# A change to a kernel

A Trainium2 kernel in raw Bass. Each change is traced through the code before it is run; then its result is given, and at the end why.

## The inputs

From the reference program:

~~~python
kernel_name = 'mk_flamingo_gated_d1_seqx_r4_45ef9e'
~~~

The reference program's inputs, by name, type and shape:

~~~text
x: float32 [4, 512, 512]
ctx_1024: float32 [4, 512, 256]
g_xattn: float32 [1]
g_ffn: float32 [1]
L0_xattn_in_proj_w: float32 [512, 256]
L0_xattn_conv_w: float32 [512, 1, 4]
L0_xattn_conv_b: float32 [512]
L0_xattn_x_proj_w: float32 [48, 512]
L0_xattn_dt_proj_w: float32 [512, 16]
L0_xattn_dt_proj_b: float32 [512]
L0_xattn_A_log: float32 [512, 16]
L0_xattn_D: float32 [512]
L0_ffn_w1: float32 [2048, 512]
L0_ffn_w2: float32 [2048, 512]
L0_ffn_w3: float32 [512, 2048]
~~~

## The kernel

This version passes the check below. Parts that the changes do not touch are left out, as marked.

~~~python
from contextlib import ExitStack
import concourse.bass as bass
from concourse import mybir
from concourse.alu_op_type import AluOpType as ALU
ACT = mybir.ActivationFunctionType
AX = mybir.AxisListType
F32 = mybir.dt.float32
BF16 = mybir.dt.bfloat16
U8 = mybir.dt.uint8
P = 128
NB, L, DM = 4, 512, 512
DC = 256
NS, RANK = 16, 16
NE = DM // P
KC = DC // P
FF = 2048
KF = FF // P
NCH = FF // 512
TAPS = 4
WCOLS = DM * FF // P
GN = 2
STEPS = NS // GN
NH = 4
MAGIC = 12582912.0
SMALL_E = 0.015625
POOL_M1 = (3, 4, 6, 7)
class Line:
    def __init__(self, sem, book, name):
        self.sem, self.marks, self.per = sem, book.setdefault(name, {}), book.get(name + " per turn", 1)
        self.book, self.name = book, name
        self.base = self.n = 0
    def turn(self, index):
        self.base, self.n = index * self.per, 0
        return self
    def did(self, ins, mark=None):
        ins.then_inc(self.sem, 1)
        self.n += 1
        if mark is not None:
            self.marks[mark] = self.n
        self.book[self.name + " per turn"] = max(self.n, self.book.get(self.name + " per turn", 0))
    def own(self, eng):
        eng.wait_ge(self.sem, self.base + self.n)
    def need(self, eng, mark, index):
        eng.wait_ge(self.sem, index * self.per + self.marks.get(mark, 1))
class Chain:
    def __init__(self, lines):
        self.lines = lines
    def need(self, eng, mark, index):
        for ln in self.lines:
            if mark in ln.marks:
                return ln.need(eng, mark, index)
def build(nc, book, x, ctx_t, in_w, xp_w, dt_w, weights, consts, out):
    u_dram = nc.dram_tensor("u_scratch", [NB, P, NE, L], F32).ap()
    dt_dram = nc.dram_tensor("dt_scratch", [NB, P, NE, L], F32).ap()
    du_dram = nc.dram_tensor("du_scratch", [NB, P, NE, L], F32).ap()
    bc_dram = nc.dram_tensor("bc_scratch", [NB, 2 * NS, L], F32).ap()
    with ExitStack() as ctx:
        def sb(name, shape, dt=F32):
            return ctx.enter_context(nc.sbuf_tensor(name, shape, dt))
        def sem(name):
            return ctx.enter_context(nc.semaphore(name))
        def line(name):
            return Line(sem("s_" + name), book, name)
        def chain(engine):
            return Chain([line(f"mlp{n}_{engine}") for n in range(3)])
        wq = sb("wq", [P, 3, WCOLS], BF16)
        arena = sb("arena", [P, 38912])
        cst = sb("cst", [P, 96])
# ... lines 69 to 72 left out
        xres = sb("xres", [P, 2, 512])
        banks = [ctx.enter_context(nc.psum_tensor(f"bank{i}", [P, 512], F32)) for i in range(8)]
        def view(at, *shape):
            n = 1
            for m in shape:
                n *= m
            v = arena[:, at:at + n]
            if len(shape) == 2:
                v = v.rearrange("p (a b) -> p a b", a=shape[0])
            if len(shape) == 3:
                v = v.rearrange("p (a b c) -> p a b c", a=shape[0], b=shape[1])
            return v
# ... lines 85 to 93 left out
        th = [view(33280, 512), view(33792, 512)]
# ... lines 95 to 98 left out
        xin = view(36864, NE, L)
        raw = view(0, 2, WCOLS)
        ctx_sb = view(16384, KC, L)
        ipw = view(17408, KC, DM)
        u2 = view(18432, 2, NE, L)
        dts = view(22528, NE, L)
        dus = view(24576, NE, L)
        ee = view(26624, NE, L)
        ln = view(28672, NE, L)
        poly = view(30720, NE, L)
        mask = view(32768, 512).bitcast(U8).rearrange("p (a b) -> p a b", a=NE)
        xpad = [view(33280, 516), view(33796, 516)]
        acc = [view(34312, 512), view(34824, 512)]
        xd = view(35336, 512)
        dtw = view(35848, DM)
        xpw = view(36360, NE, RANK + 2 * NS)
        cw = cst[:, 0:16].rearrange("p (e k) -> p e k", e=NE)
        cb, dtb, dskip = cst[:, 16:20], cst[:, 20:24], cst[:, 24:28]
        a_neg = cst[:, 28:92].rearrange("p (e n) -> p e n", e=NE)
        gates = cst[:, 92:94]
        col = iter(range(256))
        def small(n=1):
            a = next(col)
            for _ in range(n - 1):
                next(col)
            return sm[:, a:a + n]
        one, magic, nhalf = small(), small(), small(16)
        wsum, wabs, wmean, winv = small(8), small(), small(3), small()
        bn6 = small(24).rearrange("p (a b) -> p a b", a=4)
        mv4 = small(8).rearrange("p (a b) -> p a b", a=4)
        xmv = small(32).rearrange("p (a b) -> p a b", a=16)
        rstd, zbias, rstd_h, zbias_h = small(16), small(16), small(16), small(16)
        gx_h, m1d, m2d, g3d = small(), small(), small(), small()
        st6, mv, am, v1, cfac, amx, ri, cs, sa, sbv, sah, kk, k2 = (
            small(6), small(2), small(), small(), small(), small(), small(), small(), small(), small(),
# ... lines 134 to 136 left out
        d_cst, d_ctx, d_w, d_x = sem("d_cst"), sem("d_ctx"), sem("d_w"), sem("d_x")
        d_bw, d_uw, d_dtw, d_duw = sem("d_bw"), sem("d_uw"), sem("d_dtw"), sem("d_duw")
        d_bc = [sem(f"d_bc{s}") for s in range(STEPS)]
        d_dt = sem("d_dt")
        d_u, d_xin, d_out = sem("d_u"), sem("d_xin"), sem("d_out")
        s_prep, s_prep_a, s_id, s_du, s_xst = (
            sem("s_prep"), sem("s_prep_a"), sem("s_id"), sem("s_du"), sem("s_xst"))
        FV, FA, FP = line("front_vector"), line("front_scalar"), line("front_tensor")
        GV, GA, GP, GG = line("softplus_vector"), line("softplus_scalar"), line("dt_proj_tensor"), line("softplus_pool")
        WV, WA, WP = line("weight_vector"), line("weight_scalar"), line("weight_tensor")
        s_exp, s_m1v, s_m1p, s_scan, s_m2, s_sum, s_seed = (
            sem("s_exp"), sem("s_m1v"), sem("s_m1p"), sem("s_scan"), sem("s_m2"), sem("s_sum"), sem("s_seed"))
        s_dskip, s_z, s_zz, s_g = sem("s_dskip"), sem("s_z"), sem("s_zz"), sem("s_g")
        YV, YP = line("turn_vector"), line("turn_tensor")
        MV, MA, MP, MG = chain("vector"), chain("scalar"), chain("tensor"), chain("pool")
        s_gone = sem("s_gone")
        def plain(eng):
            eng.sem_inc(s_gone, 1)
        def front_tensor(pe, b, a_half=True, b_half=True):
            if b_half:
                FA.need(pe, "xd", b - 1)
                for e in range(NE):
                    GP.did(pe.matmul(banks[3 + e][:, :], dtw[0:RANK, e * P:(e + 1) * P], xd[0:RANK, :],
                                     start=True, stop=True), f"dt{e}")
            if a_half:
                pe.wait_ge(d_ctx, 16 * (b + 1))
                for e in range(NE):
                    if e >= 2:
                        FV.need(pe, f"u{e - 2}", b)
                    for k in range(KC):
                        mm = pe.matmul(banks[e % 2][:, :], ipw[:, k, e * P:(e + 1) * P], ctx_sb[:, k, :],
                                       start=(k == 0), stop=(k == KC - 1))
                    FP.did(mm, f"in{e}")
                for e in range(NE):
                    FV.need(pe, f"u{e}", b)
                    mm = pe.matmul(banks[2][0:RANK + 2 * NS, :], xpw[:, e, :], u2[:, b & 1, e, :],
                                   start=(e == 0), stop=(e == NE - 1))
                FP.did(mm, "xp")
        def front_scalar(act, b, a_half=True, b_half=True):
            def evac(e):
                FP.need(act, f"in{e}", b)
                if e >= 2:
                    FV.need(act, f"u{e - 2}", b)
                act.activation(xpad[e % 2][:, 3:3 + L], banks[e % 2][:, :], ACT.Copy)
                FA.did(act.activation(acc[e % 2], banks[e % 2][:, :], ACT.Identity,
                                      bias=cb[:, e:e + 1], scale=cw[:, e, 3:4]), f"ev{e}")
            def tanh(e):
                FV.need(act, f"conv{e}", b)
                FA.did(act.activation(banks[e % 2][:, :], acc[e % 2], ACT.Tanh), f"th{e}")
            if a_half:
                evac(0)
                evac(1)
            if b_half:
                act.wait_ge(d_dtw, 16 * b)
                act.wait_ge(s_du, b + 1)
                for e in range(NE):
                    GP.need(act, f"dt{e}", b - 1)
                    act.activation(ee[:, e, :], banks[3 + e][:, :], ACT.Abs, bias=dtb[:, e:e + 1])
                    GA.did(act.activation(dts[:, e, :], banks[3 + e][:, :], ACT.Relu,
                                          bias=dtb[:, e:e + 1]), f"relu{e}")
            if a_half:
                tanh(0)
                evac(2)
                tanh(1)
                evac(3)
            if b_half:
                GA.own(act)
                GA.did(act.activation(ee, ee, ACT.Exp, scale=-1.0), "ee")
            if a_half:
                tanh(2)
                tanh(3)
            if b_half:
                GA.own(act)
                GA.did(act.activation(ln, ee, ACT.Ln, bias=one, scale=1.0), "ln")
            if a_half:
                FP.need(act, "xp", b)
                act.wait_ge(d_bw, 16 * (b + 1))
                FA.did(act.activation(xd[0:RANK + 2 * NS, :], banks[2][0:RANK + 2 * NS, :], ACT.Copy), "xd")
        def front_vector_a(v, b):
            def conv(e):
                FA.need(v, f"ev{e}", b)
                for k in (2, 1, 0):
                    if k < 2:
                        FV.own(v)
                    FV.did(v.scalar_tensor_tensor(out=acc[e % 2], in0=xpad[e % 2][:, k:k + L],
                                                  scalar=cw[:, e, k:k + 1], in1=acc[e % 2],
                                                  op0=ALU.mult, op1=ALU.add), f"conv{e}")
            def silu(e):
                FA.need(v, f"th{e}", b)
                if e == 0:
                    v.wait_ge(d_uw, 16 * (b + 2))
                    v.wait_ge(s_du, b + 1)
                FV.did(v.scalar_tensor_tensor(out=u2[:, b & 1, e, :], in0=banks[e % 2][:, :], scalar=1.0,
                                              in1=acc[e % 2], op0=ALU.add, op1=ALU.mult), f"u{e}")
            conv(0)
            conv(1)
            silu(0)
            conv(2)
            silu(1)
            conv(3)
            silu(2)
            silu(3)
            v.wait_ge(d_x, 16 * (b + 1))
            for e in range(NE):
                FV.did(v.bn_stats(bn6[:, e, :], xin[:, e, :]))
            FV.own(v)
            plain(v)
            for e in range(NE):
                FV.did(v.bn_aggr(mv4[:, e, :], bn6[:, e, :]))
            FV.own(v)
            v.tensor_copy(xmv[:, bass.ds(4 * b, 4), :], mv4).then_inc(s_xst, 1)
        def front_vector_b(v, b):
            GA.need(v, "ee", b)
            GV.did(v.tensor_scalar(mask, ee, SMALL_E, None, ALU.is_lt))
            GA.need(v, "ln", b)
            GG.need(v, "poly", b)
            GV.own(v)
            plain(v)
            GV.did(v.copy_predicated(ln, mask, poly))
            GV.own(v)
            GV.did(v.tensor_tensor(dts, dts, ln, ALU.add), "dt")
        def front_pool_b(g, b):
            GA.need(g, "ee", b)
            plain(g)
            GG.did(g.tensor_scalar(poly, ee, 1.0 / 3.0, -0.5, ALU.mult, ALU.add))
            GG.own(g)
            GG.did(g.tensor_tensor(poly, poly, ee, ALU.mult))
            GG.own(g)
            plain(g)
            GG.did(g.tensor_scalar(poly, poly, 1.0, 1.0, ALU.mult, ALU.add))
            GG.own(g)
            GG.did(g.tensor_tensor(poly, poly, ee, ALU.mult), "poly")
            GV.need(g, "dt", b)
            g.wait_ge(d_duw, 16 * (b + 1))
            plain(g)
            g.tensor_tensor(dus, u2[:, b & 1, :, :], dts, ALU.mult).then_inc(s_du, 1)
        WC = WCOLS // 8
        def weight_scalar_sum(act, w):
            WA.turn(w)
            act.wait_ge(d_w, 16 * (w + 1))
            plain(act)
            for c in range(8):
                WA.did(act.activation(wq[:, w, c * WC:(c + 1) * WC], raw[:, w & 1, c * WC:(c + 1) * WC], ACT.Abs,
                                      accum_out=wsum[:, c:c + 1]), "sum")
        def weight_tensor(pe, w):
            WP.turn(w)
            WA.need(pe, "sum", w)
            WP.did(pe.matmul(banks[7][:, 0:8], ones[:, :], wsum, start=True, stop=True), "total")
        def weight_vector_mean(v, w):
            WV.turn(w)
            WP.need(v, "total", w)
            WV.did(v.reduce_sum(wabs, banks[7][:, 0:8], AX.X))
            WV.own(v)
            WV.did(v.tensor_scalar(wabs, wabs, 1.0 / (DM * FF), 1e-5, ALU.mult, ALU.max))
            WV.own(v)
            WV.did(v.tensor_copy(wmean[:, bass.ds(w, 1)], wabs))
            WV.did(v.reciprocal(winv, wabs), "inv")
        def weight_scalar_round(act, w):
            WV.need(act, "inv", w)
            plain(act)
            for c in range(4):
                s = slice(c * 2 * WC, (c + 1) * 2 * WC)
                WA.did(act.activation(raw[:, w & 1, s], raw[:, w & 1, s], ACT.Identity, bias=magic, scale=winv), f"r{c}")
        def weight_vector_clip(v, w):
            for c in range(4):
                s = slice(c * 2 * WC, (c + 1) * 2 * WC)
                WA.need(v, f"r{c}", w)
                WV.did(v.tensor_scalar(raw[:, w & 1, s], raw[:, w & 1, s], MAGIC + 1.0, MAGIC - 1.0, ALU.min, ALU.max))
                WV.own(v)
                WV.did(v.tensor_scalar(wq[:, w, s], raw[:, w & 1, s], MAGIC, None, ALU.subtract), "quant")
        def x_rows(b):
            return x[b].rearrange("(e p) f -> p e f", p=P)
        with nc.Block() as block:
            @block.sync
            def _(sp):
                for d in (d_bw, d_dtw, d_duw):
                    sp.sem_inc(d, 16)
                sp.sem_inc(d_uw, 32)
                sp.sem_inc(s_du, 2)
                sp.dma_start(cst[:, 0:94], consts).then_inc(d_cst, 16)
                sp.dma_start(ctx_sb, ctx_t[0]).then_inc(d_ctx, 16)
                sp.dma_start(ipw, in_w).then_inc(d_cst, 16)
                sp.dma_start(xpw, xp_w).then_inc(d_cst, 16)
                sp.dma_start(dtw[0:RANK, :], dt_w).then_inc(d_cst, 16)
                sp.dma_start(xin, x_rows(0)).then_inc(d_x, 16)
                sp.dma_start(raw[:, 0, :], weights[0]).then_inc(d_w, 16)
                def loads(b):
                    FP.need(sp, "in3", b)
                    sp.dma_start(ctx_sb, ctx_t[b + 1]).then_inc(d_ctx, 16)
                    sp.wait_ge(s_xst, b + 1)
                    sp.dma_start(xin, x_rows(b + 1)).then_inc(d_x, 16)
                def store_a(b):
                    FV.need(sp, "u3", b)
                    plain(sp)
                    sp.dma_start(u_dram[b], u2[:, b & 1, :, :]).then_inc(d_uw, 16)
                    FA.need(sp, "xd", b)
                    sp.dma_start(bc_dram[b], xd[RANK:RANK + 2 * NS, :]).then_inc(d_bw, 16)
                def store_b(b):
                    GV.need(sp, "dt", b)
                    sp.dma_start(dt_dram[b], dts).then_inc(d_dtw, 16)
                    sp.wait_ge(s_du, b + 3)
                    sp.dma_start(du_dram[b], dus).then_inc(d_duw, 16)
                loads(0)
                store_a(0)
                with sp.Fori(0, 2) as b:
                    WA.need(sp, "sum", b)
                    plain(sp)
                    sp.dma_start(raw[:, (b + 1) & 1, :], weights[b + 1]).then_inc(d_w, 16)
                    loads(b + 1)
                    store_a(b + 1)
                    store_b(b)
                    WV.need(sp, "quant", b)
                    plain(sp)
                store_a(3)
                store_b(2)
                store_b(3)
                sp.wait_ge(d_uw, 16 * (NB + 2))
                sp.wait_ge(d_bw, 16 * (NB + 1))
                sp.wait_ge(d_dtw, 16 * (NB + 1))
                sp.wait_ge(d_duw, 16 * (NB + 1))
            @block.gpsimd
            def _(g):
                g.memset(ident[:, :], 0.0).then_inc(s_id, 1)
                g.wait_ge(s_id, 1)
                g.affine_select(out=ident[:, :], in_=ident[:, :], compare_op=ALU.not_equal, fill=1.0,
                                base=0, pattern=[[-1, P]], channel_multiplier=1).then_inc(s_id, 1)
                with g.Fori(0, NB) as b:
                    GG.turn(b)
                    front_pool_b(g, b)
                g.wait_ge(s_xst, NB + 1)
                g.tensor_tensor(rstd, rstd_h, nhalf, ALU.pow).then_inc(s_id, 1)
                g.wait_ge(s_id, 3)
            @block.scalar
            def _(act):
                act.wait_ge(s_prep, 2)
                act.activation(a_neg, a_neg, ACT.Exp).then_inc(s_prep_a, 1)
                act.activation(gates, gates, ACT.Tanh).then_inc(s_prep_a, 1)
                FA.turn(0)
                front_scalar(act, 0, b_half=False)
                with act.Fori(0, 3) as b:
                    FA.turn(b + 1)
                    GA.turn(b)
                    WA.turn(b)
                    front_scalar(act, b + 1)
                    weight_scalar_sum(act, b)
                    weight_scalar_round(act, b)
                GA.turn(3)
                front_scalar(act, 4, a_half=False)
            @block.tensor
            def _(pe):
                pe.wait_ge(d_cst, 64)
                pe.wait_ge(s_prep, 2)
                FP.turn(0)
                front_tensor(pe, 0, b_half=False)
                with pe.Fori(0, 3) as b:
                    FP.turn(b + 1)
                    GP.turn(b)
                    front_tensor(pe, b + 1)
                    weight_tensor(pe, b)
                GP.turn(3)
                front_tensor(pe, 4, a_half=False)
            @block.vector
            def _(v):
                v.memset(one, 1.0)
                v.memset(magic, MAGIC)
                v.memset(nhalf, -0.5)
                v.memset(ones[:, :], 1.0)
                v.memset(xpad[0][:, 0:3], 0.0)
                v.memset(xpad[1][:, 0:3], 0.0).then_inc(s_prep, 1)
                v.wait_ge(d_cst, 64)
                v.tensor_scalar(cst[:, 0:20], cst[:, 0:20], 0.5, None, ALU.mult).then_inc(s_prep, 1)
                v.wait_ge(s_prep, 2)
                FV.turn(0)
                front_vector_a(v, 0)
                with v.Fori(0, 3) as b:
                    FV.turn(b + 1)
                    GV.turn(b)
                    front_vector_a(v, b + 1)
                    front_vector_b(v, b)
                    weight_vector_mean(v, b)
                    weight_vector_clip(v, b)
                v.wait_ge(s_xst, NB)
                v.tensor_scalar(rstd_h, xmv[:, :, 1], 1e-5, None, ALU.add).then_inc(s_xst, 1)
                GV.turn(3)
                front_vector_b(v, 3)
                v.wait_ge(s_prep_a, 2)
                v.tensor_scalar(a_neg, a_neg, -1.0, None, ALU.mult)
                v.tensor_scalar(gx_h, gates[:, 0:1], 0.5, None, ALU.mult)
                v.tensor_scalar(m1d, wmean[:, 0:1], 1.0 / 127.0, None, ALU.mult)
                v.tensor_scalar(m2d, wmean[:, 1:2], 1.0 / 127.0, None, ALU.mult)
                v.scalar_tensor_tensor(out=g3d, in0=wmean[:, 2:3], scalar=1.0 / 127.0, in1=gates[:, 1:2],
                                       op0=ALU.mult, op1=ALU.mult)
                v.wait_ge(s_id, 2)
                v.tensor_copy(ident_b[:, :], ident[:, :])
                v.wait_ge(s_id, 3)
                v.scalar_tensor_tensor(out=zbias, in0=xmv[:, :, 0], scalar=-1.0, in1=rstd,
                                       op0=ALU.mult, op1=ALU.mult).then_inc(s_prep, 1)
                v.wait_ge(s_prep, 3)
                v.tensor_scalar(rstd_h, rstd, 0.5, None, ALU.mult)
                v.tensor_scalar(zbias_h, zbias, 0.5, None, ALU.mult).then_inc(s_prep, 1)
                v.wait_ge(s_prep, 4)
        AHEAD_SCAN, AHEAD_SUM = 2, NH
        N_POOL, N_VEC = len(POOL_M1), STEPS - len(POOL_M1)
        bankY, bankAB, bankT, bankO, bankG = banks[0], banks[1:5], banks[5], banks[6], banks[7]
        bankTb, bankOb = bankT[:, :].bitcast(BF16), bankO[:, :].bitcast(BF16)
        def scanned(eng, k):
            eng.wait_ge(s_scan, k + 1 + AHEAD_SCAN)
        def step_scalar(act, b, q, s):
            k = 32 * b + 8 * q + s
            if s == 0:
                act.wait_ge(d_dt, 32 * (4 * b + q + 1))
                act.wait_ge(d_u, 16 * (4 * b + q + 1))
                plain(act)
                act.activation(ubuf, ubuf, ACT.Copy, scale=dskip[:, bass.ds(q, 1)]).then_inc(s_dskip, 1)
            scanned(act, k - 2)
            plain(act)
            for j in range(GN):
                ins = act.activation(dA[s % 2][:, j, 1:L], dtu[:, q & 1, 0, 1:L], ACT.Exp,
                                     scale=a_neg[:, q, s * GN + j:s * GN + j + 1])
            ins.then_inc(s_exp, 1)
        def m1(eng, b, q, s, done):
            scanned(eng, 32 * b + 8 * q + s - 2)
            if s < 2:
                eng.wait_ge(d_dt, 32 * (4 * b + q + 1))
            eng.wait_ge(d_bc[s], 32 * (b + 1))
            plain(eng)
            eng.tensor_tensor(dBu[s % 2], dtu[:, q & 1, 1, :].unsqueeze(1).to_broadcast([P, GN, L]),
                              bb[:, s * GN:(s + 1) * GN, :], ALU.mult).then_inc(done, 1)
        def step_vector(v, b, q, s):
            k = 32 * b + 8 * q + s
            if s not in POOL_M1:
                m1(v, b, q, s, s_m1v)
                v.wait_ge(s_m1v, N_VEC * (4 * b + q) + len([i for i in range(s + 1) if i not in POOL_M1]))
            else:
                v.wait_ge(s_m1p, N_POOL * (4 * b + q) + len([i for i in POOL_M1 if i <= s]))
            v.wait_ge(s_exp, k + 1)
            v.wait_ge(s_sum, k - NH + 1 + AHEAD_SUM)
            v.tensor_tensor_scan(hh[s % NH].rearrange("p a b -> p (a b)"), dA[s % 2].rearrange("p a b -> p (a b)"),
                                 dBu[s % 2].rearrange("p a b -> p (a b)"), 0.0, ALU.mult, ALU.add).then_inc(s_scan, 1)
        def step_pool(g, b, q, s):
            if s + 1 in POOL_M1:
                m1(g, b, q, s + 1, s_m1p)
            scanned(g, 32 * b + 8 * q + s)
            g.wait_ge(d_bc[s], 32 * (b + 1))
            g.tensor_tensor(hh[s % NH], hh[s % NH], cc[:, s * GN:(s + 1) * GN, :], ALU.mult).then_inc(s_m2, 1)
        def step_tensor(pe, b, q, s):
            k = 32 * b + 8 * q + s
            if s == 0:
                pe.wait_ge(s_dskip, 4 * b + q + 1)
                pe.wait_ge(s_g, 4 * b + q + 1)
                pe.matmul(bankY[:, :], ident[:, :], ubuf, start=True, stop=False).then_inc(s_seed, 1)
            pe.wait_ge(s_m2, k + 1)
            for j in range(GN):
                mm = pe.matmul(bankY[:, :], ident[:, :], hh[s % NH][:, j, :], start=False,
                               stop=(s == STEPS - 1 and j == GN - 1))
            mm.then_inc(s_sum, 1)
        def gate_scalar(act, b, q):
            act.wait_ge(d_xin, 16 * (b + 1))
            i = 4 * b + q
            act.wait_ge(s_g, i + 1)
            plain(act)
            act.activation(th[0], xin[:, q, :], ACT.Identity, bias=zbias[:, bass.ds(i, 1)],
                           scale=rstd[:, bass.ds(i, 1)])
            act.activation(th[1], xin[:, q, :], ACT.Tanh, bias=zbias_h[:, bass.ds(i, 1)],
                           scale=rstd_h[:, bass.ds(i, 1)]).then_inc(s_z, 1)
        def gate_vector(v, b, q):
            i = 4 * b + q
            v.wait_ge(s_z, i + 1)
            v.scalar_tensor_tensor(out=th[1], in0=th[1], scalar=1.0, in1=th[0],
                                   op0=ALU.add, op1=ALU.mult).then_inc(s_zz, 1)
            v.wait_ge(s_zz, i + 1)
            v.wait_ge(s_sum, 8 * i + STEPS + AHEAD_SUM)
            v.tensor_tensor(gbuf[:, q, :], bankY[:, :], th[1], ALU.mult).then_inc(s_g, 1)
        def turn_tensor(pe, b, half):
            for t in (2 * half, 2 * half + 1):
                bank = (bankG, bankO)[t % 2]
                if t >= 2:
                    YV.need(pe, f"x{t - 2}", b)
                for d in range(NE):
                    mm = pe.transpose(bank[:, d * P:(d + 1) * P], gbuf[:, d, t * P:(t + 1) * P], ident[:, :])
                YP.did(mm, f"t{t}")
        def turn_vector(v, b, half):
            for t in (2 * half, 2 * half + 1):
                YP.need(v, f"t{t}", b)
                YV.did(v.scalar_tensor_tensor(out=x2[:, t, :], in0=(bankG, bankO)[t % 2][:, :], scalar=gx_h,
                                              in1=xin[:, t, :], op0=ALU.mult, op1=ALU.add), f"x{t}")
# ... lines 523 to 525 left out
        AT_AB, AT_TH, AT_H, AT_SQ = (8, 9, 11, 12), (11, 12, 14, 15), (11, 12, 14, 15), (13, 14, 16, 17)
        def mlp_vector(v, i, q, at):
            m = MV.lines[at // STEPS]
            def did(ins, mark=None):
                m.did(ins, mark)
                m.own(v)
# ... lines 532 to 589 left out
        def mlp_pool(g, i, at):
            m = MG.lines[at // STEPS]
            if at == 5:
                MV.need(g, "v1", i)
                m.did(g.tensor_tensor(cfac, v1, nhalf[:, 0:1], ALU.pow), "cfac")
            if at == 17:
                MV.need(g, "v2", i)
                m.did(g.tensor_tensor(rh, v2, nhalf[:, 0:1], ALU.pow), "rh")
# ... lines 598 to 626 left out
        def mlp_tensor(pe, i, at, first):
# ... lines 628 to 655 left out
            if at in (20, 21):
# ... lines 657 to 660 left out
                m.did(mm, f"o{half}")
        def quarter(eng_name, eng, b, q, scan=True, gate=True, turn=False, tiles=(True, True, True)):
            i = 4 * b + q - 4
            before = (b - 1, NE - 1) if isinstance(q, int) and q == 0 else (b, q - 1)
# ... lines 665 to 669 left out
                def mlp(event, *more):
                    for age in (2, 1, 0):
                        if tiles[age]:
                            where = [] if eng_name in ("pool", "tensor") else [q if age == 0 else before[1]]
                            event(eng, i - age, *where, s + age * STEPS, *more)
# ... lines 675 to 732 left out
        with nc.Block() as block:
            @block.sync
            def _(sp):
                sp.sem_inc(d_out, 32)
                def load_dt(b, q):
                    sp.dma_start(dtu[:, q & 1, 0, :], dt_dram[b, :, q, :]).then_inc(d_dt, 16)
                    sp.dma_start(dtu[:, q & 1, 1, :], du_dram[b, :, q, :]).then_inc(d_dt, 16)
                def load_u(b, q):
                    sp.dma_start(ubuf, u_dram[b, :, q, :]).then_inc(d_u, 16)
                def load_bc(b, s):
                    for dst, row in ((bb, 0), (cc, NS)):
                        rows = bc_dram[b, row + s * GN:row + (s + 1) * GN, :]
                        sp.dma_start(dst[:, s * GN:(s + 1) * GN, :], rows.unsqueeze(0).to_broadcast([P, GN, L]))\
                            .then_inc(d_bc[s], 16)
                def load_x(b):
                    sp.dma_start(xin, x_rows(b)).then_inc(d_xin, 16)
                def store(i):
                    MV.need(sp, "out", i)
                    plain(sp)
                    sp.dma_start(out.rearrange("b (e p) f -> (b e) p f", p=P)[i],
                                 xres[:, i & 1, :]).then_inc(d_out, 16)
                def seeded(i):
                    sp.wait_ge(s_seed, i + 1)
                def ahead(b, q, nb, nq):
                    scanned(sp, 32 * b + 8 * q + 1)
                    plain(sp)
                    load_dt(nb, nq)
                    seeded(4 * b + q)
                    load_u(nb, nq)
# ... lines 762 to 767 left out
                with sp.Fori(1, NE - 1) as q:
                    ahead(0, q, 0, q + 1)
                def seam(b, stores=True):
                    ahead(b, NE - 1, b + 1, 0)
                    for s in range(STEPS):
                        sp.wait_ge(s_m2, 32 * b + 8 * (NE - 1) + s + 1)
                        load_bc(b + 1, s)
                    if stores:
                        store(4 * b - 3)
                    YV.need(sp, "x3", b)
                    load_x(b + 1)
                    ahead(b + 1, 0, b + 1, 1)
                    if stores:
                        store(4 * b - 2)
# ... lines 782 to 794 left out
                with sp.Fori(4 * NB - 7, 4 * NB) as i:
                    store(i)
                sp.wait_ge(d_out, 16 * (NB * NE + 2))
            @block.scalar
            def _(act):
                all_quarters("scalar", act)
            @block.vector
            def _(v):
                v.sem_inc(s_scan, AHEAD_SCAN)
                v.memset(dA[0][:, :, 0:1], 0.0).then_inc(s_prep, 1)
                v.memset(dA[1][:, :, 0:1], 0.0).then_inc(s_prep, 1)
                v.wait_ge(s_prep, 6)
                all_quarters("vector", v)
            @block.gpsimd
            def _(g):
                all_quarters("pool", g)
            @block.tensor
            def _(pe):
                pe.sem_inc(s_sum, AHEAD_SUM)
                pe.sem_inc(s_g, 1)
                all_quarters("tensor", pe)
def kernel(**inputs):
# ... lines 817 to 819 left out
    def blocks(a, n):
        return np.ascontiguousarray(a.reshape(n, P, -1).transpose(1, 0, 2).reshape(P, -1))
# ... lines 822 to 838 left out
    for _ in range(2):
        nc = bacc.Bacc("TRN2", target_bir_lowering=False, num_devices=1)
        args = [nc.dram_tensor(n, list(a.shape), F32, kind="ExternalInput").ap() for n, a in arrays.items()]
        out = nc.dram_tensor("out", [NB, L, DM], F32, kind="ExternalOutput").ap()
# ... lines 843 to 846 left out
~~~

## The check

Each version is built for the chip and then run in the instruction-level simulator with its race detector on. The run must end, and the outputs must be finite and agree with the reference within bounds. A version can fail by a data race, a semaphore race, a deadlock, NaN or inf, wrong values, a read of memory that it has not written, or a refusal by the build. The simulator fills memory that was never written with NaN and refuses most reads of bytes that still belong to an earlier tile.

## Change 1, to the kernel above

~~~diff
--- before.py
+++ after.py
@@ -102,16 +102,15 @@
         ipw = view(17408, KC, DM)
         u2 = view(18432, 2, NE, L)
         dts = view(22528, NE, L)
-        dus = view(24576, NE, L)
-        ee = view(26624, NE, L)
-        ln = view(28672, NE, L)
-        poly = view(30720, NE, L)
-        mask = view(32768, 512).bitcast(U8).rearrange("p (a b) -> p a b", a=NE)
-        xpad = [view(33280, 516), view(33796, 516)]
-        acc = [view(34312, 512), view(34824, 512)]
-        xd = view(35336, 512)
-        dtw = view(35848, DM)
-        xpw = view(36360, NE, RANK + 2 * NS)
+        ee = view(24576, NE, L)
+        ln = view(26624, NE, L)
+        poly = view(28672, NE, L)
+        mask = view(30720, 512).bitcast(U8).rearrange("p (a b) -> p a b", a=NE)
+        xpad = [view(31232 + 516 * i, 516) for i in range(NE)]
+        acc = [view(33296 + 512 * i, 512) for i in range(3)] + [xres[:, 0, :]]
+        xd = view(34832, 512)
+        dtw = view(35344, DM)
+        xpw = view(35856, NE, RANK + 2 * NS)
         cw = cst[:, 0:16].rearrange("p (e k) -> p e k", e=NE)
         cb, dtb, dskip = cst[:, 16:20], cst[:, 20:24], cst[:, 24:28]
         a_neg = cst[:, 28:92].rearrange("p (e n) -> p e n", e=NE)
@@ -122,7 +121,7 @@
             for _ in range(n - 1):
                 next(col)
             return sm[:, a:a + n]
-        one, magic, nhalf = small(), small(), small(16)
+        one, nhalf = small(), small(16)
         wsum, wabs, wmean, winv = small(8), small(), small(3), small()
         bn6 = small(24).rearrange("p (a b) -> p a b", a=4)
         mv4 = small(8).rearrange("p (a b) -> p a b", a=4)
@@ -143,7 +142,8 @@
             sem("s_prep"), sem("s_prep_a"), sem("s_id"), sem("s_du"), sem("s_xst"))
         FV, FA, FP = line("front_vector"), line("front_scalar"), line("front_tensor")
         GV, GA, GP, GG = line("softplus_vector"), line("softplus_scalar"), line("dt_proj_tensor"), line("softplus_pool")
-        WV, WA, WP = line("weight_vector"), line("weight_scalar"), line("weight_tensor")
+        TV, TA = line("last_vector"), line("last_scalar")
+        WV, WA, WP, WG = line("weight_vector"), line("weight_scalar"), line("weight_tensor"), line("weight_pool")
         s_exp, s_m1v, s_m1p, s_scan, s_m2, s_sum, s_seed = (
             sem("s_exp"), sem("s_m1v"), sem("s_m1p"), sem("s_scan"), sem("s_m2"), sem("s_sum"), sem("s_seed"))
         s_dskip, s_z, s_zz, s_g = sem("s_dskip"), sem("s_z"), sem("s_zz"), sem("s_g")
@@ -162,7 +162,7 @@
                 pe.wait_ge(d_ctx, 16 * (b + 1))
                 for e in range(NE):
                     if e >= 2:
-                        FV.need(pe, f"u{e - 2}", b)
+                        FA.need(pe, f"ev{e - 2}", b)
                     for k in range(KC):
                         mm = pe.matmul(banks[e % 2][:, :], ipw[:, k, e * P:(e + 1) * P], ctx_sb[:, k, :],
                                        start=(k == 0), stop=(k == KC - 1))
@@ -172,20 +172,12 @@
                     mm = pe.matmul(banks[2][0:RANK + 2 * NS, :], xpw[:, e, :], u2[:, b & 1, e, :],
                                    start=(e == 0), stop=(e == NE - 1))
                 FP.did(mm, "xp")
-        def front_scalar(act, b, a_half=True, b_half=True):
-            def evac(e):
+        def front_scalar(act, b, b_half=True):
+            for e in range(NE):
                 FP.need(act, f"in{e}", b)
-                if e >= 2:
-                    FV.need(act, f"u{e - 2}", b)
-                act.activation(xpad[e % 2][:, 3:3 + L], banks[e % 2][:, :], ACT.Copy)
-                FA.did(act.activation(acc[e % 2], banks[e % 2][:, :], ACT.Identity,
+                act.activation(xpad[e][:, 3:3 + L], banks[e % 2][:, :], ACT.Copy)
+                FA.did(act.activation(acc[e], banks[e % 2][:, :], ACT.Identity,
                                       bias=cb[:, e:e + 1], scale=cw[:, e, 3:4]), f"ev{e}")
-            def tanh(e):
-                FV.need(act, f"conv{e}", b)
-                FA.did(act.activation(banks[e % 2][:, :], acc[e % 2], ACT.Tanh), f"th{e}")
-            if a_half:
-                evac(0)
-                evac(1)
             if b_half:
                 act.wait_ge(d_dtw, 16 * b)
                 act.wait_ge(s_du, b + 1)
@@ -194,48 +186,35 @@
                     act.activation(ee[:, e, :], banks[3 + e][:, :], ACT.Abs, bias=dtb[:, e:e + 1])
                     GA.did(act.activation(dts[:, e, :], banks[3 + e][:, :], ACT.Relu,
                                           bias=dtb[:, e:e + 1]), f"relu{e}")
-            if a_half:
-                tanh(0)
-                evac(2)
-                tanh(1)
-                evac(3)
-            if b_half:
                 GA.own(act)
                 GA.did(act.activation(ee, ee, ACT.Exp, scale=-1.0), "ee")
-            if a_half:
-                tanh(2)
-                tanh(3)
+            for e in range(NE):
+                FV.need(act, f"conv{e}", b)
+                FA.did(act.activation(xpad[e][:, 3:3 + L], acc[e], ACT.Tanh), f"th{e}")
             if b_half:
                 GA.own(act)
                 GA.did(act.activation(ln, ee, ACT.Ln, bias=one, scale=1.0), "ln")
-            if a_half:
-                FP.need(act, "xp", b)
-                act.wait_ge(d_bw, 16 * (b + 1))
-                FA.did(act.activation(xd[0:RANK + 2 * NS, :], banks[2][0:RANK + 2 * NS, :], ACT.Copy), "xd")
+        def front_scalar_end(act, b):
+            FP.need(act, "xp", b)
+            act.wait_ge(d_bw, 16 * (b + 1))
+            FA.did(act.activation(xd[0:RANK + 2 * NS, :], banks[2][0:RANK + 2 * NS, :], ACT.Copy), "xd")
         def front_vector_a(v, b):
-            def conv(e):
+            for e in range(NE):
                 FA.need(v, f"ev{e}", b)
                 for k in (2, 1, 0):
                     if k < 2:
                         FV.own(v)
-                    FV.did(v.scalar_tensor_tensor(out=acc[e % 2], in0=xpad[e % 2][:, k:k + L],
-                                                  scalar=cw[:, e, k:k + 1], in1=acc[e % 2],
+                    FV.did(v.scalar_tensor_tensor(out=acc[e], in0=xpad[e][:, k:k + L],
+                                                  scalar=cw[:, e, k:k + 1], in1=acc[e],
                                                   op0=ALU.mult, op1=ALU.add), f"conv{e}")
-            def silu(e):
+            for e in range(NE):
                 FA.need(v, f"th{e}", b)
                 if e == 0:
                     v.wait_ge(d_uw, 16 * (b + 2))
                     v.wait_ge(s_du, b + 1)
-                FV.did(v.scalar_tensor_tensor(out=u2[:, b & 1, e, :], in0=banks[e % 2][:, :], scalar=1.0,
-                                              in1=acc[e % 2], op0=ALU.add, op1=ALU.mult), f"u{e}")
-            conv(0)
-            conv(1)
-            silu(0)
-            conv(2)
-            silu(1)
-            conv(3)
-            silu(2)
-            silu(3)
+                FV.did(v.scalar_tensor_tensor(out=u2[:, b & 1, e, :], in0=xpad[e][:, 3:3 + L], scalar=1.0,
+                                              in1=acc[e], op0=ALU.add, op1=ALU.mult), f"u{e}")
+        def row_statistics(v, b):
             v.wait_ge(d_x, 16 * (b + 1))
             for e in range(NE):
                 FV.did(v.bn_stats(bn6[:, e, :], xin[:, e, :]))
@@ -245,9 +224,10 @@
                 FV.did(v.bn_aggr(mv4[:, e, :], bn6[:, e, :]))
             FV.own(v)
             v.tensor_copy(xmv[:, bass.ds(4 * b, 4), :], mv4).then_inc(s_xst, 1)
-        def front_vector_b(v, b):
+        def small_e(v, b):
             GA.need(v, "ee", b)
             GV.did(v.tensor_scalar(mask, ee, SMALL_E, None, ALU.is_lt))
+        def front_vector_b(v, b):
             GA.need(v, "ln", b)
             GG.need(v, "poly", b)
             GV.own(v)
@@ -257,6 +237,7 @@
             GV.did(v.tensor_tensor(dts, dts, ln, ALU.add), "dt")
         def front_pool_b(g, b):
             GA.need(g, "ee", b)
+            g.wait_ge(d_duw, 16 * (b + 1))
             plain(g)
             GG.did(g.tensor_scalar(poly, ee, 1.0 / 3.0, -0.5, ALU.mult, ALU.add))
             GG.own(g)
@@ -267,40 +248,80 @@
             GG.own(g)
             GG.did(g.tensor_tensor(poly, poly, ee, ALU.mult), "poly")
             GV.need(g, "dt", b)
-            g.wait_ge(d_duw, 16 * (b + 1))
             plain(g)
-            g.tensor_tensor(dus, u2[:, b & 1, :, :], dts, ALU.mult).then_inc(s_du, 1)
+            g.tensor_tensor(poly, u2[:, b & 1, :, :], dts, ALU.mult).then_inc(s_du, 1)
+        LASTB = NB - 1
+        def last_scalar(act):
+            act.wait_ge(d_dtw, 16 * LASTB)
+            act.wait_ge(s_du, LASTB + 1)
+            for h in range(2):
+                for e in (2 * h, 2 * h + 1):
+                    GP.need(act, f"dt{e}", LASTB)
+                    act.activation(ee[:, e, :], banks[3 + e][:, :], ACT.Abs, bias=dtb[:, e:e + 1])
+                    TA.did(act.activation(dts[:, e, :], banks[3 + e][:, :], ACT.Relu, bias=dtb[:, e:e + 1]))
+                TA.own(act)
+                pair = slice(2 * h, 2 * h + 2)
+                TA.did(act.activation(ee[:, pair, :], ee[:, pair, :], ACT.Exp, scale=-1.0), f"ee{h}")
+            TA.own(act)
+            for h in range(2):
+                pair = slice(2 * h, 2 * h + 2)
+                TA.did(act.activation(ln[:, pair, :], ee[:, pair, :], ACT.Ln, bias=one, scale=1.0), f"ln{h}")
+        def last_vector(v):
+            v.wait_ge(d_duw, 16 * (LASTB + 1))
+            for h in range(2):
+                pair = slice(2 * h, 2 * h + 2)
+                p, e_, l_ = poly[:, pair, :], ee[:, pair, :], ln[:, pair, :]
+                TA.need(v, f"ee{h}", 0)
+                TV.did(v.tensor_scalar(mask[:, pair, :], e_, SMALL_E, None, ALU.is_lt))
+                TV.did(v.tensor_scalar(p, e_, 1.0 / 3.0, -0.5, ALU.mult, ALU.add))
+                TV.own(v)
+                TV.did(v.tensor_tensor(p, p, e_, ALU.mult))
+                TV.own(v)
+                TV.did(v.scalar_tensor_tensor(out=p, in0=p, scalar=1.0, in1=e_, op0=ALU.add, op1=ALU.mult))
+                TA.need(v, f"ln{h}", 0)
+                TV.own(v)
+                TV.did(v.copy_predicated(l_, mask[:, pair, :], p))
+                TV.own(v)
+                TV.did(v.tensor_tensor(dts[:, pair, :], dts[:, pair, :], l_, ALU.add), f"dt{h}")
+        def last_pool(g):
+            for h in range(2):
+                pair = slice(2 * h, 2 * h + 2)
+                TV.need(g, f"dt{h}", 0)
+                g.tensor_tensor(poly[:, pair, :], u2[:, LASTB & 1, pair, :], dts[:, pair, :], ALU.mult)\
+                    .then_inc(s_du, 1)
         WC = WCOLS // 8
-        def weight_scalar_sum(act, w):
+        def weight_scalar(act, w):
             WA.turn(w)
             act.wait_ge(d_w, 16 * (w + 1))
+            WP.need(act, "total", w - 1)
             plain(act)
             for c in range(8):
                 WA.did(act.activation(wq[:, w, c * WC:(c + 1) * WC], raw[:, w & 1, c * WC:(c + 1) * WC], ACT.Abs,
                                       accum_out=wsum[:, c:c + 1]), "sum")
         def weight_tensor(pe, w):
-            WP.turn(w)
+            WP.turn(w + 1)
             WA.need(pe, "sum", w)
             WP.did(pe.matmul(banks[7][:, 0:8], ones[:, :], wsum, start=True, stop=True), "total")
         def weight_vector_mean(v, w):
             WV.turn(w)
-            WP.need(v, "total", w)
+            WP.need(v, "total", w + 1)
             WV.did(v.reduce_sum(wabs, banks[7][:, 0:8], AX.X))
             WV.own(v)
             WV.did(v.tensor_scalar(wabs, wabs, 1.0 / (DM * FF), 1e-5, ALU.mult, ALU.max))
             WV.own(v)
             WV.did(v.tensor_copy(wmean[:, bass.ds(w, 1)], wabs))
             WV.did(v.reciprocal(winv, wabs), "inv")
-        def weight_scalar_round(act, w):
-            WV.need(act, "inv", w)
-            plain(act)
+        def weight_pool(g, w):
+            WG.turn(w)
+            WV.need(g, "inv", w)
             for c in range(4):
                 s = slice(c * 2 * WC, (c + 1) * 2 * WC)
-                WA.did(act.activation(raw[:, w & 1, s], raw[:, w & 1, s], ACT.Identity, bias=magic, scale=winv), f"r{c}")
+                plain(g)
+                WG.did(g.tensor_scalar(raw[:, w & 1, s], raw[:, w & 1, s], winv, MAGIC, ALU.mult, ALU.add), f"r{c}")
         def weight_vector_clip(v, w):
             for c in range(4):
                 s = slice(c * 2 * WC, (c + 1) * 2 * WC)
-                WA.need(v, f"r{c}", w)
+                WG.need(v, f"r{c}", w)
                 WV.did(v.tensor_scalar(raw[:, w & 1, s], raw[:, w & 1, s], MAGIC + 1.0, MAGIC - 1.0, ALU.min, ALU.max))
                 WV.own(v)
                 WV.did(v.tensor_scalar(wq[:, w, s], raw[:, w & 1, s], MAGIC, None, ALU.subtract), "quant")
@@ -313,13 +334,17 @@
                     sp.sem_inc(d, 16)
                 sp.sem_inc(d_uw, 32)
                 sp.sem_inc(s_du, 2)
-                sp.dma_start(cst[:, 0:94], consts).then_inc(d_cst, 16)
                 sp.dma_start(ctx_sb, ctx_t[0]).then_inc(d_ctx, 16)
                 sp.dma_start(ipw, in_w).then_inc(d_cst, 16)
+                sp.dma_start(cst[:, 0:94], consts).then_inc(d_cst, 16)
                 sp.dma_start(xpw, xp_w).then_inc(d_cst, 16)
                 sp.dma_start(dtw[0:RANK, :], dt_w).then_inc(d_cst, 16)
+                sp.dma_start(raw[:, 0, :], weights[0]).then_inc(d_w, 16)
                 sp.dma_start(xin, x_rows(0)).then_inc(d_x, 16)
-                sp.dma_start(raw[:, 0, :], weights[0]).then_inc(d_w, 16)
+                def load_weight(w):
+                    WA.need(sp, "sum", w - 1)
+                    plain(sp)
+                    sp.dma_start(raw[:, w & 1, :], weights[w]).then_inc(d_w, 16)
                 def loads(b):
                     FP.need(sp, "in3", b)
                     sp.dma_start(ctx_sb, ctx_t[b + 1]).then_inc(d_ctx, 16)
@@ -335,90 +360,104 @@
                     GV.need(sp, "dt", b)
                     sp.dma_start(dt_dram[b], dts).then_inc(d_dtw, 16)
                     sp.wait_ge(s_du, b + 3)
-                    sp.dma_start(du_dram[b], dus).then_inc(d_duw, 16)
+                    sp.dma_start(du_dram[b], poly).then_inc(d_duw, 16)
                 loads(0)
+                load_weight(1)
                 store_a(0)
-                with sp.Fori(0, 2) as b:
-                    WA.need(sp, "sum", b)
-                    plain(sp)
-                    sp.dma_start(raw[:, (b + 1) & 1, :], weights[b + 1]).then_inc(d_w, 16)
+                loads(1)
+                store_a(1)
+                WV.need(sp, "quant", 0)
+                load_weight(2)
+                store_b(0)
+                for b in range(1, NB - 2):
                     loads(b + 1)
                     store_a(b + 1)
                     store_b(b)
-                    WV.need(sp, "quant", b)
-                    plain(sp)
-                store_a(3)
-                store_b(2)
-                store_b(3)
+                store_a(NB - 1)
+                store_b(NB - 2)
+                for h in range(2):
+                    pair = slice(2 * h, 2 * h + 2)
+                    TV.need(sp, f"dt{h}", 0)
+                    sp.dma_start(dt_dram[LASTB, :, pair, :], dts[:, pair, :]).then_inc(d_dtw, 16)
+                    sp.wait_ge(s_du, LASTB + 3 + h)
+                    sp.dma_start(du_dram[LASTB, :, pair, :], poly[:, pair, :]).then_inc(d_duw, 16)
                 sp.wait_ge(d_uw, 16 * (NB + 2))
                 sp.wait_ge(d_bw, 16 * (NB + 1))
-                sp.wait_ge(d_dtw, 16 * (NB + 1))
-                sp.wait_ge(d_duw, 16 * (NB + 1))
+                sp.wait_ge(d_dtw, 16 * (NB + 2))
+                sp.wait_ge(d_duw, 16 * (NB + 2))
             @block.gpsimd
             def _(g):
                 g.memset(ident[:, :], 0.0).then_inc(s_id, 1)
                 g.wait_ge(s_id, 1)
                 g.affine_select(out=ident[:, :], in_=ident[:, :], compare_op=ALU.not_equal, fill=1.0,
                                 base=0, pattern=[[-1, P]], channel_multiplier=1).then_inc(s_id, 1)
-                with g.Fori(0, NB) as b:
+                with g.Fori(0, NB - 1) as b:
                     GG.turn(b)
+                    weight_pool(g, b)
                     front_pool_b(g, b)
                 g.wait_ge(s_xst, NB + 1)
                 g.tensor_tensor(rstd, rstd_h, nhalf, ALU.pow).then_inc(s_id, 1)
-                g.wait_ge(s_id, 3)
+                last_pool(g)
             @block.scalar
             def _(act):
                 act.wait_ge(s_prep, 2)
                 act.activation(a_neg, a_neg, ACT.Exp).then_inc(s_prep_a, 1)
                 act.activation(gates, gates, ACT.Tanh).then_inc(s_prep_a, 1)
-                FA.turn(0)
-                front_scalar(act, 0, b_half=False)
-                with act.Fori(0, 3) as b:
-                    FA.turn(b + 1)
-                    GA.turn(b)
-                    WA.turn(b)
-                    front_scalar(act, b + 1)
-                    weight_scalar_sum(act, b)
-                    weight_scalar_round(act, b)
-                GA.turn(3)
-                front_scalar(act, 4, a_half=False)
+                def turn(b, half_b=True, weight=True):
+                    FA.turn(b)
+                    if half_b:
+                        GA.turn(b - 1)
+                    front_scalar(act, b, half_b)
+                    if not half_b:
+                        front_scalar_end(act, b)
+                    if weight:
+                        weight_scalar(act, b)
+                    if half_b:
+                        front_scalar_end(act, b)
+                turn(0, half_b=False)
+                with act.Fori(1, NB - 1) as b:
+                    turn(b)
+                turn(NB - 1, weight=False)
+                last_scalar(act)
             @block.tensor
             def _(pe):
+                pe.sem_inc(WP.sem, 1)
                 pe.wait_ge(d_cst, 64)
                 pe.wait_ge(s_prep, 2)
                 FP.turn(0)
                 front_tensor(pe, 0, b_half=False)
-                with pe.Fori(0, 3) as b:
+                with pe.Fori(0, NB - 1) as b:
                     FP.turn(b + 1)
                     GP.turn(b)
+                    weight_tensor(pe, b)
                     front_tensor(pe, b + 1)
-                    weight_tensor(pe, b)
-                GP.turn(3)
-                front_tensor(pe, 4, a_half=False)
+                GP.turn(NB - 1)
+                front_tensor(pe, NB, a_half=False)
             @block.vector
             def _(v):
                 v.memset(one, 1.0)
-                v.memset(magic, MAGIC)
                 v.memset(nhalf, -0.5)
                 v.memset(ones[:, :], 1.0)
-                v.memset(xpad[0][:, 0:3], 0.0)
-                v.memset(xpad[1][:, 0:3], 0.0).then_inc(s_prep, 1)
+                for e in range(NE):
+                    ins = v.memset(xpad[e][:, 0:3], 0.0)
+                ins.then_inc(s_prep, 1)
                 v.wait_ge(d_cst, 64)
                 v.tensor_scalar(cst[:, 0:20], cst[:, 0:20], 0.5, None, ALU.mult).then_inc(s_prep, 1)
                 v.wait_ge(s_prep, 2)
                 FV.turn(0)
                 front_vector_a(v, 0)
-                with v.Fori(0, 3) as b:
+                row_statistics(v, 0)
+                with v.Fori(0, NB - 1) as b:
                     FV.turn(b + 1)
                     GV.turn(b)
+                    weight_vector_mean(v, b)
                     front_vector_a(v, b + 1)
+                    row_statistics(v, b + 1)
+                    small_e(v, b)
+                    weight_vector_clip(v, b)
                     front_vector_b(v, b)
-                    weight_vector_mean(v, b)
-                    weight_vector_clip(v, b)
                 v.wait_ge(s_xst, NB)
                 v.tensor_scalar(rstd_h, xmv[:, :, 1], 1e-5, None, ALU.add).then_inc(s_xst, 1)
-                GV.turn(3)
-                front_vector_b(v, 3)
                 v.wait_ge(s_prep_a, 2)
                 v.tensor_scalar(a_neg, a_neg, -1.0, None, ALU.mult)
                 v.tensor_scalar(gx_h, gates[:, 0:1], 0.5, None, ALU.mult)
@@ -428,6 +467,7 @@
                                        op0=ALU.mult, op1=ALU.mult)
                 v.wait_ge(s_id, 2)
                 v.tensor_copy(ident_b[:, :], ident[:, :])
+                last_vector(v)
                 v.wait_ge(s_id, 3)
                 v.scalar_tensor_tensor(out=zbias, in0=xmv[:, :, 0], scalar=-1.0, in1=rstd,
                                        op0=ALU.mult, op1=ALU.mult).then_inc(s_prep, 1)
~~~

### Trace

1. The diff, hunk by hunk.
   - Layout: `dus` goes, later views shift down, there are four `xpad` and four `acc` (`acc[3]` is `xres[:, 0, :]`).
   - `magic` goes. Lines TV, TA and WG are new.
   - `front_tensor`: the bank wait becomes `ev{e-2}`.
   - `front_scalar`: tanh writes `xpad`, and the `xd` copy moves to `front_scalar_end`.
   - `front_vector_a` uses straight loops. `row_statistics` and `small_e` are split out.
   - `front_pool_b`: the product goes into `poly`, and the `d_duw` wait comes first.
   - `last_scalar`, `last_vector` and `last_pool` handle batch 3 in halves.
   - Weights: rounding moves to Pool, WP turns shift by one, and `WP.need(act, "total", w - 1)` is new.
   - The engine blocks are reordered, and the sync queue is partly unrolled.

2. Layout. `ee` 24576, `ln` 26624, `poly` 28672, `mask` 30720 to 31232. `xpad` takes 4*516 and ends at 33296. Three `acc` end at 34832, `xd` at 35344, `dtw` at 35856, and `xpw` (192 words) at 36048. `xin` starts at 36864, so nothing overlaps. The printed uses of `xres` are in the second block.

3. Are `xpad` and `acc` reused too early? At turn b the scalar engine writes `xpad[e]`, last read by `u{e}` of b-1. Its own `front_scalar_end(b-1)` waited for `"xp"`, and that matmul waited for `u3`. Within a turn, tanh waits for `conv{e}`, after the last tap has read `xpad`. The three zero columns stay untouched. Closed.

4. Banks 0 and 1: for e=2 and e=3 the tensor engine waits for `ev0` and `ev1`. For e=0 and e=1 of turn b+1, `FA.need(pe, "xd", b)` follows all evacuations of turn b. Tanh no longer writes a bank. Closed.

5. WP counts: `pe.sem_inc(WP.sem, 1)` gives 1, and totals 0, 1, 2 give 2, 3, 4. The vector wait is (w+1)+1: 2, 3, 4, which is right. The scalar wait is (w-1)+1: 0, 1, 2, one short of total w-1. Is `wsum` overwritten while the matmul reads it? Before `weight_scalar(1)`, `front_scalar(1)` waited for `in0..in3` of turn 1. Those matmuls follow `weight_tensor(0)` on the tensor queue, and the Trainium skill's TensorE page says matmuls complete in program order. The short wait is covered.

6. Bank 7 is rewritten by total w+1 after sum w+1. The scalar engine reached that sum past `conv` of turn w+1, which on the vector queue follows `weight_vector_mean(w)` with its `WV.own`. Closed.

7. Pool rounding: `tensor_scalar` on SBUF, with `winv` as a [P,1] scalar and MAGIC immediate, touches no PSUM. `WV.need(g, "inv", w)` orders it after the sums. The clip waits for `r{c}`, and `winv` is rewritten only after clip w has waited for `r3`. `raw` half 0 is reloaded after `quant` 0 and sum 1. Closed.

8. Sync queue, is there a cycle? `load_weight(1)` needs sum 0, which depends on nothing queued after it. `loads(1)` needs `in3` of turn 1 and `s_xst` 2. `quant` 0 needs `small_e(0)`, x rows 1 (loaded by `loads(0)`) and Pool's rounds, all available. `store_b(0)` then raises `d_dtw` to 32, which scalar turn 2 requires. Turn 3 requires 48, given by `store_b(1)`. `loads(2)` and `store_a(2)` need only earlier work. No cycle appears.

9. `poly` as product buffer: `front_pool_b(b)` waits for `d_duw` 16*(b+1), so the store of batch b-1 has landed before `poly` is rewritten. `last_vector` waits for 64 = 16 + 3*16, meaning stores 0, 1 and 2. Correct.

10. Reuse of `ee`, `ln` and `dts` in the regular turns. `s_du` starts at 2, and Pool's batches 0, 1, 2 take it to 3, 4, 5. `d_dtw` starts at 16, and stores 0, 1, 2 take it to 32, 48, 64. At scalar turn b, softplus batch b-1 is written after `act.wait_ge(d_dtw, 16 * b)` and `act.wait_ge(s_du, b + 1)`. For b=3, batch 2 is written after 48 and 4, so batch 1 has been consumed. Correct.

11. `last_scalar` writes batch 3 into the same `ee` and `dts`. Its predecessor is batch 2, so it needs `d_dtw` 64 and `s_du` 5. The removed call `front_scalar(act, 4, a_half=False)` waited for exactly 16*4=64 and 4+1=5. The new lines are `act.wait_ge(d_dtw, 16 * LASTB)` and `act.wait_ge(s_du, LASTB + 1)` with `LASTB = NB - 1` = 3, hence 48 and 4. Turn 3 already had both values, so these waits hold nothing back.

12. Does another wait cover batch 2? Next comes `GP.need(act, f"dt{e}", LASTB)`. The tensor engine issues those matmuls after `xd` of turn 3, which depends on `xp` of turn 3 and so on vector `u3` of turn 3. In vector iteration 2 the order is `front_vector_a(v, 3)`, `row_statistics`, `small_e(v, 2)`, `weight_vector_clip`, `front_vector_b(v, 2)`. `u3` therefore comes before every vector read of batch 2. Pool reads `ee` in `front_pool_b(2)` after `GA.need(g, "ee", 2)`, and the scalar engine never waits for Pool's `"poly"` there. `TA.own` concerns the scalar engine only.

13. The unordered pairs are concrete. Scalar Abs writes `ee[:, 0, :]` for batch 3 against `small_e(2)` and Pool's polynomial reading `ee`. Scalar Relu writes `dts[:, 0, :]` against `tensor_tensor(dts, dts, ln, ALU.add)` of batch 2, Pool's product read, and the `dt_dram[2]` store. The later Ln writes `ln` against `copy_predicated` of batch 2. The vector engine has row statistics ahead of its batch 2 work and eight clip instructions ahead of `front_vector_b(v, 2)`, so the overlap is likely in time too.

14. Final counts: `s_du` 6 and 7 match `LASTB + 3 + h`. `d_dtw` and `d_duw` end at 16+48+32=96=16*(NB+2). The run could end, so no hang comes ahead of the race.

15. Weighing: the short WP wait is covered by matmul order, while the short pair in `last_scalar` is covered by nothing. That missing order exists on every schedule, and wrong batch 2 values would be its consequence. The left-out parts of `all_quarters`, `kernel`, `mlp_*` and `quarter` are not needed here. The forecast is a data race on `ee` and `dts` between the scalar engine and the vector engine, Pool and the store.

Verdict before the run: it fails with a data race (chance of passing: 4 in 100).

### Result

The version failed with a data race.

~~~text
RaceCondition: Single-core race (core 0)
WRITE(arena) without proper synchronization with prior op READ(arena) which is Pool instruction #36, but this WRITE is only synchronized with Pool instructions through #27.
Prior Instruction I-204 :  PL TensorTensor wait:S[s_softplus_pool]>=R[Pool_tmp_201] out=[dt.float32@arena_set+28672:[[38912, 128], [1, 2048]]] in=[dt.float32@arena_set+28672:[[38912, 128], [1, 2048]], dt.float32@arena_set+24576:[[38912, 128], [1, 2048]]] op=AluOpType.mult  update:S[s_softplus_pool]++1
Current Instruction I-514 : ACT Activation wait:S[s_dt_proj_tensor]>=13 out=[dt.float32@arena_set+24576:[[38912, 128], [1, 512]]] in=[dt.float32@bank3_set:[[512, 128], [1, 512]], dt.float32@cst_set+20:[[96, 128], [1, 1]], 1, 0] func=ActivationFunctionType.Abs 
~~~

## Trying a fix

Steps 11 to 13 found it. I-514 is `last_scalar`'s first Abs, waiting for `s_dt_proj_tensor` 13 and writing `ee` at 24576; I-204 is Pool's unfinished polynomial `tensor_tensor`, which reads it. The two waits need batch 2's counts: `d_dtw` 64 and `s_du` 5.

~~~diff
--- before.py
+++ after.py
@@ -253,6 +253,6 @@
         LASTB = NB - 1
         def last_scalar(act):
-            act.wait_ge(d_dtw, 16 * LASTB)
-            act.wait_ge(s_du, LASTB + 1)
+            act.wait_ge(d_dtw, 16 * (LASTB + 1))
+            act.wait_ge(s_du, LASTB + 2)
             for h in range(2):
                 for e in (2 * h, 2 * h + 1):
~~~

`s_du` 5 follows Pool's product of batch 2, hence its polynomial and the vector work on `ee`, `ln` and `dts`; `d_dtw` 64 follows that batch's store. Both come from work that needs nothing of `last_scalar`, so no cycle arises. Increments for batch 3 follow these waits. The short `total` wait stays covered by tensor queue order. A second fault hidden in the reordered weight path or in the second block is the remaining risk. Chance of passing: 88 in 100.

The patched version passed the check.

The run confirms that with `d_dtw` at 64 and `s_du` at 5 the race is gone and no later one shows; the patched version was not run on a chip. The patch cures the fault and keeps the whole change. It gives up only the unsafe overlap of `last_scalar` with batch 2, and adds the wait before the Abs although the store reads only `dts`. The code shows no other place that has to be mended.

## Why change 1 failed

The deciding rule is from the Trainium skill's architecture page: engines run in parallel, and only semaphores order them. Before the change these buffers were protected by the call `front_scalar(act, 4, a_half=False)`, whose opening waits scaled with the turn number 4, not with the batch number 3. A chip could corrupt batch 2 through the same missing order (not run).

The trace in hindsight. The forecast of the trace was right. Steps 11 and 12 decided it: the first compares the new waits with those of the removed call, and the second shows that the tensor chain through `xd` does not reach Pool's batch 2. The patched version keeps the short `WP.need(act, "total", w - 1)`, which agrees with step 5, and keeps the layout and queue order of steps 2 and 8. The `dts` and `ln` overlaps of step 13 follow from the same waits, but the message does not show them.

To carry over. When a last trip of a loop is peeled into its own function, work out the numbers of its opening waits and compare them with those of the removed call. A threshold that the previous turn had already met orders nothing.
